# Feed-forward tail: a new split of the gelu low parts between GpSimd and the Vector engine, and the last output group stored block by block

A Trainium2 kernel in raw Bass, reviewed for correctness before it was run.

## The reference

~~~python
import numpy as np
import jax
import jax.numpy as jnp
def _softmax(x, axis=-1):
    return jax.nn.softmax(x, axis=axis)
def _gelu(x):
    return jax.nn.gelu(x, approximate=True)
def _silu(x):
    return jax.nn.silu(x)
def _sigmoid(x):
    return jax.nn.sigmoid(x)
def _layernorm(x, axis=-1, eps=1e-05):
    m = jnp.mean(x, axis=axis, keepdims=True)
    v = jnp.var(x, axis=axis, keepdims=True)
    return (x - m) / jnp.sqrt(v + eps)
def _scatter_add(tgt, idx, src, axis=0):
    return tgt.at[idx].add(src)
def _segment_sum(src, seg, n):
    return jax.ops.segment_sum(src, seg, n)
kernel_name = 'mk_adj_preln_d1_adj_r2_e80e70'
def setup_inputs(seed: int=0):
    np.random.seed(seed)
    _w = jnp.asarray
    def _rec_inputs():
        import jax
        import jax.numpy as jnp
        _gk = jax.random.key(seed)
        x = -0.0005207 + 1.001 * jax.random.normal(jax.random.fold_in(_gk, 1), (2048, 256), jnp.float32)
        _w = (1.0 + jnp.arange(2048, dtype=jnp.float32)) ** (-0.5)
        _w = _w / _w.mean()
        _pij = jnp.clip(0.00195312 * _w[:, None] * _w[None, :], 0.0, 1.0)
        _a = jax.random.uniform(jax.random.fold_in(_gk, 2), (2048, 2048)) < _pij
        adj = _a.astype(jnp.int32)
        _nm = jnp.ones((2048,), dtype=bool)
        nodemask = jnp.where(_nm, 1.0, 0.0).astype(jnp.int32)
        return (x, adj, nodemask)
    x, adj, nodemask = _rec_inputs()
    def _L0_gnn_setup():
        import jax, jax.numpy as jnp
        import numpy as np
        D = 256
        H = 8
        HD = D // H
        EPS = 1e-05
        NEG = -1e+30
        def layer_norm(x, scale, bias):
            mu = jnp.mean(x, axis=-1, keepdims=True)
            var = jnp.mean(jnp.square(x - mu), axis=-1, keepdims=True)
            return (x - mu) * jax.lax.rsqrt(var + EPS) * scale + bias
        key = jax.random.key(seed)
        ks = jax.random.split(key, 16)
        S = T = 2048
        inp = {'h_source': jax.random.normal(ks[0], (S, D), jnp.float32), 'h_target': jax.random.normal(ks[1], (T, D), jnp.float32), 'edge_mask': jax.random.randint(ks[2], (T, S), 0, 2, jnp.int32), 'source_mask': jnp.ones((S,), jnp.int32), 'target_mask': jnp.ones((T,), jnp.int32), 'ln1_scale': jnp.ones((D,), jnp.float32), 'ln1_bias': jnp.zeros((D,), jnp.float32), 'Wq': jax.random.normal(ks[3], (D, D), jnp.float32) / np.sqrt(D), 'bq': jnp.zeros((D,), jnp.float32), 'Wk': jax.random.normal(ks[4], (D, D), jnp.float32) / np.sqrt(D), 'bk': jnp.zeros((D,), jnp.float32), 'Wv': jax.random.normal(ks[5], (D, D), jnp.float32) / np.sqrt(D), 'bv': jnp.zeros((D,), jnp.float32), 'Wo': jax.random.normal(ks[6], (D, D), jnp.float32) / np.sqrt(D), 'bo': jnp.zeros((D,), jnp.float32), 'ln2_scale': jnp.ones((D,), jnp.float32), 'ln2_bias': jnp.zeros((D,), jnp.float32), 'W1': jax.random.normal(ks[7], (D, 4 * D), jnp.float32) / np.sqrt(D), 'W2': jax.random.normal(ks[8], (4 * D, D), jnp.float32) / np.sqrt(4 * D)}
        return inp
    _L0_gnn_all = _L0_gnn_setup()
    _L0_gnn_in = {k: v for k, v in _L0_gnn_all.items() if k in ('h_target', 'ln1_scale', 'ln1_bias', 'Wq', 'bq', 'Wk', 'bk', 'Wv', 'bv', 'Wo', 'bo', 'ln2_scale', 'ln2_bias', 'W1', 'W2')}
    del _L0_gnn_all
    return {'x': x, 'adj': adj, 'nodemask': nodemask, 'L0_gnn_h_target': _L0_gnn_in['h_target'], 'L0_gnn_ln1_scale': _L0_gnn_in['ln1_scale'], 'L0_gnn_ln1_bias': _L0_gnn_in['ln1_bias'], 'L0_gnn_Wq': _L0_gnn_in['Wq'], 'L0_gnn_bq': _L0_gnn_in['bq'], 'L0_gnn_Wk': _L0_gnn_in['Wk'], 'L0_gnn_bk': _L0_gnn_in['bk'], 'L0_gnn_Wv': _L0_gnn_in['Wv'], 'L0_gnn_bv': _L0_gnn_in['bv'], 'L0_gnn_Wo': _L0_gnn_in['Wo'], 'L0_gnn_bo': _L0_gnn_in['bo'], 'L0_gnn_ln2_scale': _L0_gnn_in['ln2_scale'], 'L0_gnn_ln2_bias': _L0_gnn_in['ln2_bias'], 'L0_gnn_W1': _L0_gnn_in['W1'], 'L0_gnn_W2': _L0_gnn_in['W2']}
def reference(x, adj, nodemask, L0_gnn_h_target, L0_gnn_ln1_scale, L0_gnn_ln1_bias, L0_gnn_Wq, L0_gnn_bq, L0_gnn_Wk, L0_gnn_bk, L0_gnn_Wv, L0_gnn_bv, L0_gnn_Wo, L0_gnn_bo, L0_gnn_ln2_scale, L0_gnn_ln2_bias, L0_gnn_W1, L0_gnn_W2):
    import jax
    import jax.numpy as jnp
    def _L0_gnn_ref(h_source, h_target, edge_mask, source_mask, target_mask, ln1_scale, ln1_bias, Wq, bq, Wk, bk, Wv, bv, Wo, bo, ln2_scale, ln2_bias, W1, W2):
        import jax, jax.numpy as jnp
        import numpy as np
        D = 256
        H = 8
        HD = D // H
        EPS = 1e-05
        NEG = -1e+30
        def layer_norm(x, scale, bias):
            mu = jnp.mean(x, axis=-1, keepdims=True)
            var = jnp.mean(jnp.square(x - mu), axis=-1, keepdims=True)
            return (x - mu) * jax.lax.rsqrt(var + EPS) * scale + bias
        smask = (source_mask == 1)[:, None]
        tmask = (target_mask == 1)[:, None]
        hs = layer_norm(h_source, ln1_scale, ln1_bias)
        ht = layer_norm(h_target, ln1_scale, ln1_bias)
        hs = jnp.where(smask, hs, 0.0)
        ht = jnp.where(tmask, ht, 0.0)
        T, S = (ht.shape[0], hs.shape[0])
        q = (ht @ Wq + bq).reshape(T, H, HD) / jnp.sqrt(jnp.float32(HD))
        k = (hs @ Wk + bk).reshape(S, H, HD)
        v = (hs @ Wv + bv).reshape(S, H, HD)
        logits = jnp.einsum('thd,shd->hts', q, k)
        logits = jnp.where(edge_mask[None] != 0, logits, NEG)
        probs = jax.nn.softmax(logits, axis=-1)
        ctx = jnp.einsum('hts,shd->thd', probs, v).reshape(T, D)
        attn = ctx @ Wo + bo
        attn = jnp.where(tmask, attn, 0.0)
        ht = ht + attn
        ht = layer_norm(ht, ln2_scale, ln2_bias)
        ht = jnp.where(tmask, ht, 0.0)
        ff = jax.nn.gelu(ht @ W1) @ W2
        return ht + ff
    h = jnp.maximum(_layernorm(x, axis=-1), 0.0)
    x = x + _L0_gnn_ref(h, L0_gnn_h_target, adj, nodemask, nodemask, L0_gnn_ln1_scale, L0_gnn_ln1_bias, L0_gnn_Wq, L0_gnn_bq, L0_gnn_Wk, L0_gnn_bk, L0_gnn_Wv, L0_gnn_bv, L0_gnn_Wo, L0_gnn_bo, L0_gnn_ln2_scale, L0_gnn_ln2_bias, L0_gnn_W1, L0_gnn_W2)
    return x
_drawn_inputs = setup_inputs
def setup_inputs(seed=0):
    import zlib
    import numpy as np
    out = dict(_drawn_inputs(seed))
    spreads = {'L0_gnn_ln1_scale': (1.0, 0.2),
     'L0_gnn_ln1_bias': (0.0, 0.1),
     'L0_gnn_bq': (0.0, 0.455),
     'L0_gnn_bk': (0.0, 0.8),
     'L0_gnn_bv': (0.0, 0.1),
     'L0_gnn_bo': (0.0, 0.1),
     'L0_gnn_ln2_scale': (1.0, 0.2),
     'L0_gnn_ln2_bias': (0.0, 0.1)}
    factors = {}
    for name, (base, spread) in spreads.items():
        noise = np.random.default_rng([zlib.crc32(name.encode()), seed]).standard_normal(out[name].shape)
        drawn = base * np.exp(spread * noise) if base else spread * noise
        out[name] = jnp.asarray(drawn.astype(out[name].dtype))
    for name, factor in factors.items():
        out[name] = (out[name] * factor).astype(out[name].dtype)
    return out
~~~

## The kernel before

This version passed the check below.

Parts that the change does not touch are left out, as marked.

~~~python
from contextlib import ExitStack
import concourse.bass as bass
from concourse import mybir
ALU = mybir.AluOpType
ACT = mybir.ActivationFunctionType
AX = mybir.AxisListType
F32 = mybir.dt.float32
F32R = mybir.dt.float32r
I32 = mybir.dt.int32
P = 128
N = 2048
D = 256
H = 8
HD = D // H
F = 4 * D
EPS = 1e-5
NEG = 1e30
HUGE = 3e38
QSCALE = -float(HD) ** -0.5
NB = N // P
DC = D // P
FC = F // P
GT = 512
GB = GT // P
NG = N // GT
HG = P // HD
PAIR = 2 * P
NPAIR = N // PAIR
CH = 1024
UCH = 2 * N // CH
PCH = UCH * H
PAIRS_IN_BODY = 2
BCH = PAIRS_IN_BODY * PCH
BU = PAIRS_IN_BODY * H
TRIPS = NPAIR // PAIRS_IN_BODY
EXP_LAG = 3
T_LAG = 4
PV_LAG = T_LAG + UCH
CTX_LAG = PV_LAG + UCH
SUM_LAG = CTX_LAG + UCH * (HG - 1) + 1
SUM_COPY_LAG = SUM_LAG + 1
DEN_AT = EXP_LAG + 4
SCH = UCH * HG
TURN_AT, COPY_AT, SPREAD_AT, NORM_AT, OUT_AT, MIDDLE_AT = 1, 2, 3, 4, 5, 9
PR = 4
MR = 16
CR = HG
FR = 4
POOL_LOW = (0, 2, 4)
VECTOR_LOW = tuple(f for f in range(FC) if f not in POOL_LOW)
def program(nc, x, adj, nodemask, h_target, ln1_scale, ln1_bias, Wq, bq, Wk, bk, Wv, bv, Wo, bo,
            ln2_scale, ln2_bias, W1, W2, out):
    with ExitStack() as ctx:
        def sb(name, shape, dt=F32):
            return ctx.enter_context(nc.sbuf_tensor(name, shape, dt))
        def sem(name):
            return ctx.enter_context(nc.semaphore(name))
        parts_scr = nc.dram_tensor("parts_scr", (2, 2, D, N), F32).ap()
        ctx_scr = nc.dram_tensor("ctx_scr", (D, N), F32).ap()
        ht_scr = nc.dram_tensor("ht_scr", (N, D), F32).ap()
        kst = sb("kst", [P, H, N], F32R)
        qst = sb("qst", [P, 2, H, PAIR], F32R)
        vals = sb("vals", [P, NB, D])
        prob = sb("prob", [P, PR, N])
        probT = sb("probT", [P, 2, NB, PAIR])
        mask = sb("mask", [P, 2, 2, N])
        cpart = sb("cpart", [P, CR, PAIR])
        csum = sb("csum", [P, 2, PAIR])
        cin0 = sb("cin0", [P, DC, GT])
        ident = sb("ident", [P, P])
        part_sel = sb("part_sel", [P, HD])
        head_sel_r = sb("head_sel_r", [H, D], F32R)
        minhalf = sb("minhalf", [P, MR])
        minrow = sb("minrow", [P, MR // 2])
        denhalf = sb("denhalf", [P, 2, 2, 2, H])
        den = sb("den", [P, NB, H])
        rden = sb("rden", [P, NB, H])
        half_neg = sb("half_neg", [P, GB])
        nmask_i = sb("nmask_i", [NB, P], I32)
        nmask_r = sb("nmask_r", [NB, P])
        bias_r = sb("bias_r", [2 * DC, P])
        nmaskf = sb("nmaskf", [P, NB])
        kbias = sb("kbias", [P, DC])
        qbias_s = sb("qbias_s", [P, DC])
        stats = sb("stats", [P, GB, 6])
        stats2 = sb("stats2", [P, GB, 6])
        mv = sb("mv", [P, 2, GB, 2])
        mv2 = sb("mv2", [P, 2, GB, 2])
        vareps = sb("vareps", [P, 2, GB])
        rstd = sb("rstd", [P, 2, GB])
        rstd1 = sb("rstd1", [P, 2, GB])
        nbias = sb("nbias", [P, 2, GB])
        nbias1 = sb("nbias1", [P, 2, GB])
        tmpa = sb("tmpa", [P, GB])
        tmpb = sb("tmpb", [P, GB])
        tmpc = sb("tmpc", [P, GB])
        xs = prob[:, 0:2, :].rearrange("p a (b d) -> p (a b) d", d=D)
        turned_ring = prob[:, 2, :].rearrange("p (r c n) -> p r c n", r=2, c=DC)
        spare = probT[:, 1, :, :].rearrange("p b t -> p (b t)")
        ring_f = spare[:, 0:FR * GT].rearrange("p (r n) -> p r n", r=FR)
        ofs = FR * GT
        s1_bc = spare[:, ofs:ofs + D]
        b1_bc = spare[:, ofs + D:ofs + 2 * D]
        ofs += 2 * D
        wqkv = spare[:, ofs:ofs + 3 * DC * D].rearrange("p (w c n) -> p w c n", w=3, c=DC)
        cspare = cpart[:, :, :].rearrange("p r t -> p (r t)")
        bv_bc = cspare[:, 0:D]
        head_sel = cspare[0:H, D:2 * D]
        ring_hl = mask[:, 1, :, :].rearrange("p a n -> p (a n)").bitcast(F32R).rearrange(
            "p (r s n) -> p r s n", r=FR, s=2)
        w12 = mask[:, 0, :, :]
        w12h = qst[:, :, :, :].rearrange("p b h t -> p b (h t)")
        k1 = kst[:, :, :].rearrange("p h n -> p (h n)")
        gelh, gell = (k1[:, s * FC * GT:(s + 1) * FC * GT].rearrange("p (c n) -> p c n", c=FC)
                      for s in range(2))
        ofs = 2 * FC * GT
        w12l = k1[:, ofs:ofs + 2 * FC * D].rearrange("p (w n) -> p w n", w=2)
        ofs += 2 * FC * D
        hidTh, hidTl = (k1[:, ofs + s * DC * GT:ofs + (s + 1) * DC * GT].rearrange("p (c n) -> p c n", c=DC)
                        for s in range(2))
        w1h, w1l = (w[:, 0, :].rearrange("p (c f) -> p c f", c=DC) for w in (w12h, w12l))
        w2h, w2l = (w[:, 1, :].rearrange("p (c d) -> p c d", c=FC) for w in (w12h, w12l))
        ofs += 2 * DC * GT
        rdT = k1[0:H, ofs:ofs + 4 * GT].rearrange("p (g s n) -> p g s n", g=2, s=2)
        gel = prob[:, 0:2, :].rearrange("p a (c n) -> p (a c) n", n=GT)
        htin = prob[:, 2, 0:GB * D].rearrange("p (b d) -> p b d", d=D)
        cin_rest = probT[:, :, :, :].rearrange("p b s t -> p (b s t)")[:, 0:(NG - 1) * DC * GT].rearrange(
            "p (g c n) -> p g c n", g=NG - 1, c=DC)
        cins = [cin0[:]] + [cin_rest[:, g, :, :] for g in range(NG - 1)]
        m1 = mask[:, 1, :, :].rearrange("p a n -> p (a n)")
        s2_bc = m1[:, 0:D]
        b2_bc = m1[:, D:2 * D]
        bo_bc = m1[:, 2 * D:3 * D]
        hid = m1[:, 1024:2048].rearrange("p (b d) -> p b d", d=D)
        xres = m1[:, 3072:4096].rearrange("p (b d) -> p b d", d=D)
        ht2 = vals[:, 0:2 * GB, :]
        wo = m1[:, 2048:2048 + DC * D].rearrange("p (c n) -> p c n", c=DC)
        score = [ctx.enter_context(nc.psum_tensor(f"score{i}", [P, CH], F32)) for i in range(2)]
        trA = ctx.enter_context(nc.psum_tensor("trA", [P, GT], F32))
        trB = ctx.enter_context(nc.psum_tensor("trB", [P, GT], F32))
        pv = ctx.enter_context(nc.psum_tensor("pv", [P, GT], F32))
        psum_sum = ctx.enter_context(nc.psum_tensor("psum_sum", [P, GT], F32))
        bank = [score[0][:, 0:GT], score[0][:, GT:CH], score[1][:, 0:GT], score[1][:, GT:CH],
                trA[:, :], trB[:, :], pv[:, :], psum_sum[:, :]]
        s_rows = sem("mask_and_biases_loaded")
        s_w1 = sem("ln1_loaded")
        s_w = sem("weights_loaded")
        s_ident = sem("identity_ready")
        s_rowsf = sem("mask_as_float")
        s_rowsT = sem("mask_and_biases_turned")
        s_xin = [sem(f"group_loaded{g}") for g in range(2 * NG)]
        s_adj0 = sem("adj_loaded0")
        s_adj1 = sem("adj_loaded1")
        s_psel = sem("part_selector_ready")
        s_biases = sem("biases_copied")
        s_zero = sem("constants_zeroed")
        s_const = sem("constants_ready")
        s_stat = sem("stats_taken")
        s_mv1 = sem("moments_x")
        s_mv2 = sem("moments")
        s_pc = sem("pool_small_step")
        s_r1 = sem("rstd_x_ready")
        s_r2 = sem("rstd_ready")
        s_relu = sem("relu_done")
        s_xn = sem("normalised")
        s_sc = sem("scaled")
        s_ln = sem("ln1_done")
        s_tp = sem("rows_transposed")
        s_tcD = sem("transposes_copied_vector")
        s_tcA = sem("transposes_copied_scalar")
        s_prj = sem("projected")
        s_vp = sem("values_projected")
        s_f = sem("projection_copied")
        s_hi = sem("high_part")
        s_lo = sem("low_part")
        s_ve = sem("values_copied")
        s_parts = [sem(f"parts_stored{r}") for r in range(FR)]
        s_kst = sem("keys_stacked")
        s_qst = [sem(f"queries_stacked{b}") for b in range(2)]
        s_hts = sem("targets_stored")
        s_htin = sem("targets_loaded")
        s_m0 = sem("first_mask_ready")
        s_m = sem("mask_ready")
        s_qk = sem("scores_ready")
        s_mx = sem("minimum_taken")
        s_nm = sem("minimum_of_row")
        s_exp = sem("exp_done")
        s_trA = sem("transposed_a")
        s_trB = sem("transposed_b")
        s_evA = sem("copied_a")
        s_evB = sem("copied_b")
        s_pv = sem("context_summed")
        s_ctx = sem("context_copied")
        s_sum = sem("parts_summed")
        s_sumc = sem("sums_copied")
        s_cst = [sem(f"context_stored{r}") for r in range(2)]
        s_den = sem("denominators")
        s_wol = sem("output_weights_loaded")
        s_w3 = sem("ln2_and_bias_loaded")
        s_w1l = sem("ffn_weights1_loaded")
        s_w2l = sem("ffn_weights2_loaded")
        s_w1s = sem("ffn_weights1_split")
        s_w2s = sem("ffn_weights2_split")
        s_cin = [sem(f"context_loaded{g}") for g in range(NG)]
        s_xr = sem("x_loaded")
        s_rd = sem("reciprocals")
        s_rt = sem("reciprocals_transposed")
        s_rtc = sem("reciprocals_high_part")
        s_rtl = sem("reciprocals_low_part")
        s_hsel = sem("head_selector_ready")
        s_rb = sem("reciprocals_spread")
        s_cn = sem("context_normalised")
        s_wo = sem("output_projected")
        s_h1 = sem("bias_added")
        s_h2 = sem("residual_added")
        s_st3 = sem("stats_taken3")
        s_mv3 = sem("moments3")
        s_p3 = sem("pool_small_step3")
        s_r3 = sem("rstd3_ready")
        s_n1 = sem("centred3")
        s_n2 = sem("ln2_affine")
        s_n3 = sem("ln2_masked")
        s_t3 = sem("ln2_transposed")
        s_c3 = sem("ln2_high_part")
        s_c3l = sem("ln2_low_part")
        s_f1 = sem("ffn1_done")
        s_g = sem("gelu_done")
        s_gl = sem("gelu_low_part_vector")
        s_glp = sem("gelu_low_part_pool")
        s_f2 = sem("ffn2_done")
        s_y1 = sem("ffn_added")
        s_y2 = sem("x_added")
        s_out = sem("out_stored")
        def rows(a, g):
            return a.rearrange("(b p) d -> p b d", p=P)[:, g * GB:(g + 1) * GB, :]
        def wait(eng, s, value):
            if isinstance(value, int) and value <= 0:
                return
            eng.wait_ge(s, value)
        block = ctx.enter_context(nc.Block())
        STEPS = [("t", 0)] + [("s", g) for g in range(NG)] + [("t", g) for g in range(1, NG)]
        SLOTS = NG
        SOURCES = [k for k, (kind, _) in enumerate(STEPS) if kind == "s"]
        LAST_SOURCE = SOURCES[-1]
        def is_source(k):
            return STEPS[k][0] == "s"
        def sources_until(k):
            return sum(1 for j in SOURCES if j <= k)
        def targets_until(k):
            return k + 1 - sources_until(k)
        def tokens(k):
            return xs[:, k % SLOTS * GB:(k % SLOTS + 1) * GB, :]
        def turned(k):
            return turned_ring[:, k % 2, :, :]
        def slot_uses(r, s):
            return len([q for q in range(s) if q % FR == r])
        QUADRANTS = {1: (0, 1, 0, 1), 0: (0, 0, 1, 1)}
        def load_adj(sp, pair, s):
            b = 0 if s is s_adj0 else 1
            sp.dma_start(
                mask[:, b, :, :].bitcast(I32),
                adj[bass.ds(pair * PAIR, PAIR), :].rearrange("(b p) n -> p b n", p=P)).then_inc(s, 16)
        def load_queries(sp, pair, b):
            for quad in range(4):
                sp.dma_start(
                    qst[HD * quad:HD * (quad + 1), b, :, :].bitcast(F32),
                    parts_scr[0, QUADRANTS[0][quad], :, bass.ds(pair * PAIR, PAIR)].rearrange(
                        "(h d) n -> d h n", d=HD)).then_inc(s_qst[b], 16)
        @block.sync
        def _(sp):
            def load_rows(k):
                kind, g = STEPS[k]
                sp.dma_start(tokens(k), rows(x if kind == "s" else h_target, g)).then_inc(s_xin[k], 16)
            load_rows(0)
            load_rows(1)
            sp.dma_start(nmask_i[:], nodemask.rearrange("(b p) -> b p", p=P)).then_inc(s_rows, 16)
            sp.dma_start(bias_r[0:DC, :], bq.rearrange("(c p) -> c p", p=P)).then_inc(s_rows, 16)
            sp.dma_start(bias_r[DC:2 * DC, :], bk.rearrange("(c p) -> c p", p=P)).then_inc(s_rows, 16)
            sp.dma_start(s1_bc, ln1_scale.rearrange("(a d) -> a d", a=1).to_broadcast([P, D])).then_inc(s_w1, 16)
            sp.dma_start(b1_bc, ln1_bias.rearrange("(a d) -> a d", a=1).to_broadcast([P, D])).then_inc(s_w1, 16)
            load_rows(2)
            for j, w in enumerate((Wq, Wk, Wv)):
                sp.dma_start(wqkv[:, j, :, :], w.rearrange("(c p) n -> p c n", p=P)).then_inc(s_w, 16)
            sp.dma_start(bv_bc, bv.rearrange("(a d) -> a d", a=1).to_broadcast([P, D])).then_inc(s_w, 16)
            load_rows(3)
            load_adj(sp, 0, s_adj0)
            def stack_keys(k):
                for s in range(k * DC, (k + 1) * DC):
                    sp.wait_ge(s_parts[s % FR], 16 * slot_uses(s % FR, s + 1))
                at = STEPS[k][1] * GT
                for quad in range(4):
                    sp.dma_start(
                        kst[HD * quad:HD * (quad + 1), :, at:at + GT].bitcast(F32),
                        parts_scr[1, QUADRANTS[1][quad], :, at:at + GT].rearrange(
                            "(h d) n -> d h n", d=HD)).then_inc(s_kst, 16)
            for s in range(len(STEPS) * DC):
                k, c = s // DC, s % DC
                kind, g = STEPS[k]
                which = 1 if kind == "s" else 0
                if c == 0:
                    if kind == "t":
                        sp.wait_ge(s_ln, GB * (k + 1))
                        sp.dma_start(rows(ht_scr, g), tokens(k)).then_inc(s_hts, 16)
                    if k + SLOTS < len(STEPS):
                        sp.wait_ge(s_tp, DC * (k + 1))
                        if kind == "t":
                            sp.wait_ge(s_hts, 16 * targets_until(k))
                        load_rows(k + SLOTS)
                sp.wait_ge(s_lo, s + 1)
                sp.wait_ge(s_hi, s + 1)
                sp.dma_start(
                    parts_scr[which, :, c * P:(c + 1) * P, g * GT:(g + 1) * GT].rearrange("s p n -> p s n"),
                    ring_hl[:, s % FR, :, :].bitcast(F32)).then_inc(s_parts[s % FR], 16)
                if c == DC - 1 and k >= 1 and is_source(k - 1):
                    stack_keys(k - 1)
                if c == DC - 1 and k == LAST_SOURCE + 1:
                    load_queries(sp, 0, 0)
            for r in range(FR):
                sp.wait_ge(s_parts[r], 16 * slot_uses(r, len(STEPS) * DC))
            load_adj(sp, 1, s_adj1)
            load_queries(sp, 1, 1)
            def store(i, v):
                p, c = v // DC, v % DC
                pair = i * PAIRS_IN_BODY + p
                sp.wait_ge(s_sumc, i * (BU // HG) + v + 1)
                sp.nop(nofuse=True)
                sp.dma_start(ctx_scr[c * P:(c + 1) * P, bass.ds(pair * PAIR, PAIR)],
                             csum[:, v % 2, :]).then_inc(s_cst[v % 2], 16)
            def refill(i, p):
                pair = i * PAIRS_IN_BODY + p
                sp.wait_ge(s_mx, pair * PCH + PCH)
                sp.nop(nofuse=True)
                load_adj(sp, pair + 2, (s_adj0, s_adj1)[p])
                sp.wait_ge(s_qk, pair * PCH + PCH)
                sp.nop(nofuse=True)
                load_queries(sp, pair + 2, p)
            def body(i, first, last):
                for p in range(PAIRS_IN_BODY):
                    if not (first and p == 0):
                        store(i, DC * p - 1)
                    store(i, DC * p)
                    if not last:
                        refill(i, p)
            body(0, True, False)
            with sp.Fori(1, TRIPS - 1) as i:
                body(i, False, False)
            body(TRIPS - 1, False, True)
            def load_context(g):
                sp.dma_start(cins[g], ctx_scr[:, g * GT:(g + 1) * GT].rearrange("(c p) n -> p c n", p=P)
                             ).then_inc(s_cin[g], 16)
            for r in range(2):
                sp.wait_ge(s_cst[r], 16 * (NPAIR * DC // 2 - 1))
            load_context(0)
            sp.wait_ge(s_mx, (NPAIR - 1) * PCH)
            for j, (w, s) in enumerate(((W1, s_w1l), (W2, s_w2l))):
                sp.dma_start(w12[:, j, :].rearrange("p (c f) -> p c f", f=w.shape[1]),
                             w.rearrange("(c p) f -> p c f", p=P)).then_inc(s, 16)
            sp.wait_ge(s_mx, NPAIR * PCH)
            sp.dma_start(wo, Wo.rearrange("(c p) n -> p c n", p=P)).then_inc(s_wol, 16)
            for dst, v in ((s2_bc, ln2_scale), (b2_bc, ln2_bias), (bo_bc, bo)):
                sp.dma_start(dst, v.rearrange("(a d) -> a d", a=1).to_broadcast([P, D])).then_inc(s_w3, 16)
            sp.wait_ge(s_trB, NPAIR * PCH)
            sp.dma_start(htin, rows(ht_scr, 0)).then_inc(s_htin, 16)
            sp.wait_ge(s_pv, NPAIR * H)
            for g in range(1, NG - 1):
                load_context(g)
            store(TRIPS, -1)
            for r in range(2):
                sp.wait_ge(s_cst[r], 16 * (NPAIR * DC // 2))
            load_context(NG - 1)
            for g in range(NG):
                if g >= 1:
                    sp.wait_ge(s_out, 16 * g)
                sp.dma_start(xres, rows(x, g)).then_inc(s_xr, 16)
                if g + 1 < NG:
                    sp.wait_ge(s_h2, GB * (g + 1))
                    sp.dma_start(htin, rows(ht_scr, g + 1)).then_inc(s_htin, 16)
                sp.wait_ge(s_y2, GB * (g + 1))
                sp.dma_start(rows(out, g), xres).then_inc(s_out, 16)
            sp.wait_ge(s_out, 16 * NG)
        @block.gpsimd
        def _(pool):
            pool.memset(ident[:], 0.0).then_inc(s_zero, 1)
            pool.memset(head_sel, 0.0).then_inc(s_zero, 1)
            pool.memset(half_neg[:], -0.5).then_inc(s_const, 1)
            pool.wait_ge(s_zero, 1)
            pool.affine_select(out=ident[:], in_=ident[:], compare_op=ALU.not_equal, fill=1.0, base=0,
                               pattern=[[-1, P]], channel_multiplier=1).then_inc(s_ident, 1)
            pool.wait_ge(s_rows, 16 * 3)
            pool.tensor_scalar(nmask_r[:], nmask_i[:], 1.0, None, ALU.is_equal).then_inc(s_rowsf, 1)
            pool.wait_ge(s_zero, 2)
            pool.affine_select(out=head_sel.rearrange("h (g d) -> h g d", d=HD),
                               in_=head_sel.rearrange("h (g d) -> h g d", d=HD),
                               compare_op=ALU.not_equal, fill=1.0, base=0,
                               pattern=[[-1, H], [0, HD]], channel_multiplier=1).then_inc(s_const, 1)
            pool.wait_ge(s_const, 1)
            PIECES = 16
            step = [0]
            def small(ins):
                step[0] += 1
                ins.then_inc(s_pc, 1)
                pool.wait_ge(s_pc, step[0])
            def root(var, b, dst):
                small(pool.tensor_scalar(vareps[:, b, :], var, EPS, None, ALU.add))
                small(pool.tensor_tensor(dst, vareps[:, b, :], half_neg[:], ALU.pow))
            def norm_x(k):
                b, n = k % 2, sources_until(k)
                pool.wait_ge(s_mv1, GB * n)
                if n > 2:
                    pool.wait_ge(s_relu, GB * (n - 2))
                root(mv[:, b, :, 1], b, rstd1[:, b, :])
                small(pool.tensor_tensor(tmpa[:], mv[:, b, :, 0], rstd1[:, b, :], ALU.mult))
                pool.tensor_scalar(nbias1[:, b, :], tmpa[:], -1.0, None, ALU.mult).then_inc(s_r1, 1)
            def norm(k):
                b, g = k % 2, STEPS[k][1]
                pool.wait_ge(s_mv2, GB * (k + 1))
                if k >= 2:
                    pool.wait_ge(s_xn, GB * (k - 1))
                if k == 0:
                    pool.wait_ge(s_rowsT, 2)
                root(mv2[:, b, :, 1], b, tmpb[:])
                small(pool.tensor_tensor(rstd[:, b, :], tmpb[:], nmaskf[:, g * GB:(g + 1) * GB], ALU.mult))
                small(pool.tensor_tensor(tmpc[:], mv2[:, b, :, 0], rstd[:, b, :], ALU.mult))
                pool.tensor_scalar(nbias[:, b, :], tmpc[:], -1.0, None, ALU.mult).then_inc(s_r2, 1)
            def scale(k):
                if k == 0:
                    pool.wait_ge(s_w1, 32)
                for j in range(GB):
                    pool.wait_ge(s_xn, GB * k + j + 1)
                    t = tokens(k)[:, j, :]
                    pool.tensor_tensor(t, t, s1_bc, ALU.mult).then_inc(s_sc, 1)
            def convert(b, k, s, count):
                w = 2 * N // PIECES
                a = mask[:, b, :, :].rearrange("p a n -> p (a n)")[:, k * w:(k + 1) * w]
                pool.wait_ge(s, count)
                pool.nop(nofuse=True)
                pool.tensor_scalar(a, a.bitcast(I32), 0.0, NEG, ALU.is_equal, ALU.mult).then_inc(s_m, 1)
            for st in range(len(STEPS) + 1):
                if st < len(STEPS) and is_source(st):
                    norm_x(st)
                if 0 <= st - 1:
                    norm(st - 1)
                if 0 <= st - 1:
                    scale(st - 1)
            def body(i, last):
                for t in range(BCH // 2):
                    p, j = t // (PCH // 2), t % (PCH // 2)
                    pp = (p - 1) % 2
                    fresh = not (last and p == 1)
                    pool.wait_ge(s_mx, i * BCH + 2 * t + 2)
                    if t >= MR // 2 or not (isinstance(i, int) and i == 0):
                        pool.wait_ge(s_exp, i * BCH + 2 * t - MR + 2)
                    pool.nop(nofuse=True)
                    pool.tensor_scalar(minrow[:, t % (MR // 2):t % (MR // 2) + 1],
                                       minhalf[:, 2 * t % MR:2 * t % MR + 1],
                                       minhalf[:, (2 * t + 1) % MR:(2 * t + 1) % MR + 1], None,
                                       ALU.min).then_inc(s_nm, 1)
                    if fresh and 5 <= j < 5 + PIECES // 2:
                        load = 16 * (i + 2) if p == 1 else 16 * (i + 1)
                        for k in (2 * (j - 5), 2 * (j - 5) + 1):
                            convert(pp, k, (s_adj0, s_adj1)[pp], load)
            body(0, False)
            with pool.Fori(1, TRIPS - 1) as i:
                body(i, False)
            body(TRIPS - 1, True)
            def norm3(g):
                b = g % 2
                pool.wait_ge(s_mv3, GB * (g + 1))
                small3(pool.tensor_scalar(vareps[:, b, :], mv[:, b, :, 1], EPS, None, ALU.add))
                if g >= 2:
                    pool.wait_ge(s_n2, GB * (g - 1))
                pool.tensor_tensor(rstd[:, b, :], vareps[:, b, :], half_neg[:], ALU.pow).then_inc(s_r3, 1)
            step3 = [0]
            def small3(ins):
                step3[0] += 1
                ins.then_inc(s_p3, 1)
                pool.wait_ge(s_p3, step3[0])
            def add_x(g):
                for j in range(GB):
                    pool.wait_ge(s_y1, GB * g + j + 1)
                    pool.wait_ge(s_xr, 16 * (g + 1))
                    pool.tensor_tensor(xres[:, j, :], xres[:, j, :], ht2[:, g % 2 * GB + j, :], ALU.add).then_inc(s_y2, 1)
            def low_weights(j, s):
                pool.wait_ge(s, 1)
                pool.tensor_tensor(w12l[:, j, :], w12[:, j, :], w12h[:, j, :].bitcast(F32),
                                   ALU.subtract).then_inc(s, 1)
            def gelu_low(g):
                for f in POOL_LOW:
                    pool.wait_ge(s_g, 2 * (FC * g + f + 1))
                    pool.tensor_tensor(gell[:, f, :], gel[:, f, :], gelh[:, f, :].bitcast(F32),
                                       ALU.subtract).then_inc(s_glp, 1)
            low_weights(0, s_w1s)
            norm3(0)
            low_weights(1, s_w2s)
            for g in range(NG):
                gelu_low(g)
                if g + 1 < NG:
                    norm3(g + 1)
                add_x(g)
        @block.scalar
        def _(act):
            act.wait_ge(s_rowsT, 1)
            act.activation(qbias_s[:], bank[7][:, NB:NB + DC], ACT.Copy, scale=QSCALE).then_inc(s_biases, 1)
            act.activation(kbias[:], bank[7][:, NB + DC:NB + 2 * DC], ACT.Copy).then_inc(s_biases, 1)
            def relu(k):
                b, n = k % 2, sources_until(k)
                act.wait_ge(s_r1, n)
                for j in range(GB):
                    t = tokens(k)[:, j, :]
                    act.activation(t, t, ACT.Relu, bias=nbias1[:, b, j:j + 1],
                                   scale=rstd1[:, b, j:j + 1]).then_inc(s_relu, 1)
            def normalise(k):
                b = k % 2
                act.wait_ge(s_r2, k + 1)
                for j in range(GB):
                    t = tokens(k)[:, j, :]
                    act.activation(t, t, ACT.Identity, bias=nbias[:, b, j:j + 1],
                                   scale=rstd[:, b, j:j + 1]).then_inc(s_xn, 1)
            def copy_turned(k):
                act.wait_ge(s_tp, DC * k + 2)
                if k >= 2:
                    act.wait_ge(s_prj, DC * (k - 1))
                    wait(act, s_vp, GB * sources_until(k - 2))
                act.activation(turned(k)[:, 1, :], bank[1], ACT.Copy).then_inc(s_tcA, 1)
            def copy_projected(k):
                for c in range(DC):
                    s = k * DC + c
                    act.wait_ge(s_prj, s + 1)
                    if s >= FR:
                        act.wait_ge(s_lo, s - FR + 1)
                    keys = is_source(k)
                    if s == 0:
                        act.wait_ge(s_biases, 2)
                    act.activation(ring_f[:, s % FR, :], bank[2 + s % 2], ACT.Identity,
                                   bias=(kbias if keys else qbias_s)[:, c:c + 1],
                                   scale=1.0 if keys else QSCALE).then_inc(s_f, 1)
                for c in range(DC):
                    s = k * DC + c
                    act.wait_ge(s_f, s + 1)
                    if s >= FR:
                        act.wait_ge(s_parts[s % FR], 16 * (s // FR))
                    act.activation(ring_hl[:, s % FR, 0, :], ring_f[:, s % FR, :],
                                   ACT.Copy).then_inc(s_hi, 1)
            for st in range(len(STEPS) + 4):
                if 0 <= st - 3 < len(STEPS):
                    copy_turned(st - 3)
                if st < len(STEPS) and is_source(st):
                    relu(st)
                if 0 <= st - 3 < len(STEPS):
                    copy_projected(st - 3)
                if 0 <= st - 1 < len(STEPS):
                    normalise(st - 1)
            def exps(i, m):
                t, half = m // 2, m % 2
                p, c, h = m // PCH, (m % UCH) // 2, m // UCH % H
                wait(act, s_nm, i * (BCH // 2) + t + 1)
                wait(act, s_mx, i * BCH + 2 * t + 2)
                a = prob[:, (t + PR // 2) % PR, half * CH:(half + 1) * CH]
                if m % PCH == 0:
                    wait(act, s_den, i * PAIRS_IN_BODY + p - 1)
                act.activation(a, a, ACT.Exp, bias=minrow[:, t % (MR // 2):t % (MR // 2) + 1], scale=-1.0,
                               accum_out=denhalf[:, p % 2, half, c, h:h + 1]).then_inc(s_exp, 1)
            def copy_b(i, m):
                u, c, half = m // UCH, (m % UCH) // 2, m % 2
                wait(act, s_trB, i * BCH + m + 1)
                if m % UCH == 0:
                    wait(act, s_pv, i * BU + u - 1)
                act.activation(
                    probT[:, u % 2, half * 8 + 4:half * 8 + 8, c * P:(c + 1) * P],
                    trB[:].rearrange("p (s t) -> p s t", t=P), ACT.Copy).then_inc(s_evB, 1)
            def copy_context(i, u):
                wait(act, s_pv, i * BU + u + 1)
                if u % HG == 0:
                    wait(act, s_sum, i * (BU // HG) + u // HG)
                act.activation(cpart[:, u % CR, :], pv[:, 0:PAIR], ACT.Copy).then_inc(s_ctx, 1)
            def slice_(i, n, first, over):
                def lagging(lag):
                    return not (first and n < lag) and not (over and n >= lag)
                if n % UCH == 0 and lagging(CTX_LAG):
                    copy_context(i, (n - CTX_LAG) // UCH)
# ... lines 581 to 604 left out
            def mask3(g):
                for j in range(GB):
                    act.wait_ge(s_n2, GB * g + j + 1)
                    if g >= 2:
                        act.wait_ge(s_y2, GB * (g - 1))
                    act.activation(ht2[:, g % 2 * GB + j, :], hid[:, j, :], ACT.Copy,
                                   scale=nmaskf[:, g * GB + j:g * GB + j + 1]).then_inc(s_n3, 1)
# ... lines 612 to 635 left out
        def _(dve):
# ... lines 637 to 834 left out
            def gelu_low(g, f):
                if g >= 0 and f not in POOL_LOW:
                    dve.wait_ge(s_g, 2 * (FC * g + f + 1))
                    dve.tensor_tensor(gell[:, f, :], gel[:, f, :],
# ... lines 839 to 871 left out
        def _(pe):
# ... lines 873 to 1047 left out
            def ffn2(g, js):
# ... lines 1049 to 1052 left out
                for j in js:
                    if GB * g + j >= 2:
                        pe.wait_ge(s_y1, GB * g + j - 1)
                    for f in range(FC):
                        if j == 0:
                            if f in POOL_LOW:
                                pe.wait_ge(s_glp, len(POOL_LOW) * g + POOL_LOW.index(f) + 1)
                            else:
                                pe.wait_ge(s_gl, len(VECTOR_LOW) * g + VECTOR_LOW.index(f) + 1)
# ... lines 1062 to 1083 left out
_INS = ["x", "adj", "nodemask", "L0_gnn_h_target", "L0_gnn_ln1_scale", "L0_gnn_ln1_bias",
        "L0_gnn_Wq", "L0_gnn_bq", "L0_gnn_Wk", "L0_gnn_bk", "L0_gnn_Wv", "L0_gnn_bv", "L0_gnn_Wo",
        "L0_gnn_bo", "L0_gnn_ln2_scale", "L0_gnn_ln2_bias", "L0_gnn_W1", "L0_gnn_W2"]
def kernel(**inputs):
# ... lines 1088 to 1092 left out
    for name in _INS:
        a = np.ascontiguousarray(inputs[name])
        arrays[f"in_{name}"] = a
        args.append(nc.dram_tensor(f"in_{name}", a.shape, mybir.dt.from_np(a.dtype), kind="ExternalInput").ap())
    out = nc.dram_tensor("out_0", (N, D), F32, kind="ExternalOutput").ap()
# ... lines 1098 to 1101 left out
~~~

## The change

The second feed-forward matmul uses gelu activations split into a high and a low part, and the low-part subtraction is shared between GpSimd and the Vector engine. The change leaves GpSimd with two of the eight chunks, 1 and 3, so the Vector engine makes chunk 0 and the matmul need not wait at its start for GpSimd to finish the previous group's residual add. It also splits the final group's output store into one DMA per 128-row block, each sent once its block is added, so that the closing transfer overlaps the last additions.

~~~diff
--- before.py
+++ after.py
@@ -45,9 +45,9 @@
 PR = 4
 MR = 16
 CR = HG
 FR = 4
-POOL_LOW = (0, 2, 4)
+POOL_LOW = (1, 3)
 VECTOR_LOW = tuple(f for f in range(FC) if f not in POOL_LOW)
 def program(nc, x, adj, nodemask, h_target, ln1_scale, ln1_bias, Wq, bq, Wk, bk, Wv, bv, Wo, bo,
             ln2_scale, ln2_bias, W1, W2, out):
     with ExitStack() as ctx:
@@ -374,11 +374,15 @@
                 sp.dma_start(xres, rows(x, g)).then_inc(s_xr, 16)
                 if g + 1 < NG:
                     sp.wait_ge(s_h2, GB * (g + 1))
                     sp.dma_start(htin, rows(ht_scr, g + 1)).then_inc(s_htin, 16)
-                sp.wait_ge(s_y2, GB * (g + 1))
-                sp.dma_start(rows(out, g), xres).then_inc(s_out, 16)
-            sp.wait_ge(s_out, 16 * NG)
+                if g + 1 < NG:
+                    sp.wait_ge(s_y2, GB * (g + 1))
+                    sp.dma_start(rows(out, g), xres).then_inc(s_out, 16)
+            for j in range(GB):
+                sp.wait_ge(s_y2, GB * (NG - 1) + j + 1)
+                sp.dma_start(rows(out, NG - 1)[:, j, :], xres[:, j, :]).then_inc(s_out, 16)
+            sp.wait_ge(s_out, 16 * (NG - 1 + GB))
         @block.gpsimd
         def _(pool):
             pool.memset(ident[:], 0.0).then_inc(s_zero, 1)
             pool.memset(head_sel, 0.0).then_inc(s_zero, 1)
~~~

## The check

The check is the build for the chip, then a run in the instruction-level simulator with its race detector on. The run must end, and the outputs must be finite and agree with the reference within bounds. The ways it can end:

A. it passes
B. a data race: two accesses to the same memory (SBUF, PSUM or DRAM) that nothing orders, a PSUM bank conflict among them
C. a semaphore race: a wait that different increments can meet, or an increment or clear that is not ordered with a wait and can change what the wait sees
D. deadlock or hang: instructions wait on each other for ever, whether the build finds the cycle, the simulator stops, or the run times out
E. NaN or inf turns up in an output or on the way
F. wrong values: finite, but they differ from the reference by more than the check allows
G. a read of memory that was never written or still holds another tile's data, or an access out of bounds
H. the build refuses the kernel: no space, an operand or instruction that the hardware rules do not allow, or a check of the builder such as low-precision accumulation
I. the chip stops the program with an error

## The review, before the run

**Output store, counts.** NG = 4 and GB = 4. Groups 0 to 2 still store whole, adding 16 each to `s_out`, which gives 48. The guard `if g >= 1: sp.wait_ge(s_out, 16 * g)` asks for 16, 32 and 48. All three are met by whole-group stores before any per-block store is issued. The four block stores add 64, for 112 in total. The last wait is `16 * (NG - 1 + GB)` = 112, so only the full sum meets it. Four DMAs share a semaphore in flight, but no intermediate value is waited on, so early engine completions cannot mislead a wait.

**Output store, data.** `add_x` increments `s_y2` once per block, in order on one engine. The wait `GB * (NG - 1) + j + 1` asks for 13 to 16, which is exactly when `xres[:, j, :]` of group 3 is written. GpSimd may be writing block j+1 while block j is read, but these are disjoint 1 KiB ranges of each partition. Destination rows are disjoint too. Nothing reloads `xres` after group 3. Both sides of each DMA are [128, 256] with a contiguous last dimension.

**Loop order on SP.** At g = 3 the loop waits for 48, loads `xres`, and skips both the `htin` reload and the store. `add_x(3)` needs `s_xr` = 64, which that load supplies. There is no cycle.

**Low-part counts.** `VECTOR_LOW` becomes (0, 2, 4, 5, 6, 7). GpSimd increments `s_glp` twice per group and PE waits for 2g+1 at f=1 and 2g+2 at f=3. The Vector engine increments `s_gl` six times per group and PE waits for 6g+1 to 6g+6 in ascending f. Both sides derive from the same tuples, and the Vector engine filters with `f not in POOL_LOW`. Every chunk therefore has one writer and one matching wait, provided that the hidden loop calls `gelu_low` for every f in order, as the filter implies.

**Inputs to each subtraction.** Both engines wait for `s_g >= 2 * (FC * g + f + 1)`, the same formula for any f. Moving a chunk between engines leaves its order behind the gelu and the high part unchanged.

**Reuse of `gel`, `gelh`, `gell`.** PE waits for all eight low parts at j = 0, so completion of `ffn2` for a group covers every low-part read on either engine. The Scalar gelu of the next group must already wait for PE because of `gelh`. `gell` is overwritten only after `s_g` of the new group, whichever engine writes it.

**Lost ordering edges.** GpSimd now reaches only chunk 3 of the gelu before `norm3(g + 1)`, where before it reached chunk 4. `norm3` has its own `s_mv3` and `s_n2` waits, and `add_x` has `s_y1` and `s_xr`. PE no longer waits on `s_glp` before f=0. That matmul needs `w2l`, which has its own `s_w2s` increment. Its PSUM reuse is guarded by `s_y1`, and GpSimd cannot touch PSUM.

**Deadlock.** GpSimd waits for strictly less than before. The Vector engine gains waits for chunks 0, 2 and 4. This is the place that deserves the least trust, because its slot order is not shown. A cycle would need work that gelu 0, 2 or 4 depends on to sit after that call but before the next chunk's call. Chunk 1 already required both halves of the ln2 output, and chunks 3 and 5 already waited on either side of chunk 4. The `g >= 0` guard fits a regular per-f slot loop, which makes such a cycle unlikely.

**Numerics and build.** The subtraction is the same with the same dtypes, and the Vector engine already writes `gell` this way for other chunks. No new allocation appears, and integer indexing of rearranged views is already used elsewhere.

Chances: A 87%, B 4%, C 2%, D 4%, E 0.5%, F 1%, G 0.5%, H 0.5%, I 0.5%.

Forecast: A

## The result

The version passed the check.

## Which parts matter

Each of these was run through the same check:

- the change without its part at lines 49 to 49 (from `POOL_LOW = (0, 2, 4)`) of the kernel before: passed the check
- the change without its part at lines 378 to 380 (from `sp.wait_ge(s_y2, GB * (g + 1))`) of the kernel before: passed the check

## Why

The change does two separate things, and each run with one part left out also passed. Neither part depends on the other.

**Block stores read finished data.** GpSimd writes `xres[:, j, :]` in `add_x` and increments `s_y2` once per block, in order. For the last group SP waits on `GB * (NG - 1) + j + 1`, which is 13, 14, 15 and 16. Each value is reached only when block j of group 3 has been added. GpSimd may be writing block j+1 at that moment, but that is a different 1 KiB range of each partition. A wait of `GB * (NG - 1) + j` would have let SP read a block before its add (not run).

**Counts on `s_out`.** Groups 0 to 2 still store whole and add 48. The reload guard `sp.wait_ge(s_out, 16 * g)` asks for 16, 32 and 48, and in code order the block stores come after all of them. The four block stores add 64, and the last wait is `16 * (NG - 1 + GB)`, which is 112. Only the full sum meets it. The old value `16 * NG` is 64, which 16 of the later 64 increments would have met with stores still in flight (not run).

**One producer and one wait per chunk.** `VECTOR_LOW` is derived from `POOL_LOW`, so it becomes (0, 2, 4, 5, 6, 7). The matmul's waits use `len` and `index` of the same tuples. They ask for 2g+1 and 2g+2 on `s_glp`, and 6g+1 to 6g+6 on `s_gl`. A count written as a literal 3 or 5 would not have followed the move.

**Reuse of `gell` by GpSimd.** Chunks 1 and 3 are now written by GpSimd. In its code `add_x(g)` stands before `gelu_low(g + 1)` and waits for `s_y1` of every block of group g, the semaphore named `ffn_added`. `gelu_low` also waits on `s_g` of the new group. For chunks 0, 2 and 4, now on the Vector engine, the printed order is the `s_g` wait. What holds the gelu behind the previous matmul lies in lines left out.

**A transitive edge that went away.** GpSimd runs `low_weights(1, s_w2s)` before `gelu_low(0)`. While chunk 0 belonged to GpSimd, the matmul's first `s_glp` wait also implied that `w2l` was written. Now the first wait, at f = 0, is on `s_gl`, which in the printed lines implies nothing about `w2l`. The low-part write waits for 1 on `s_w2s` and then increments it, and a wait that counts this later increment, before the first use of `w2l`, would close the gap. That wait would be in the lines left out of `ffn2` or before it. The race detector found nothing in the full change, so some order holds in this program.

**No cycle.** GpSimd's last gelu wait in a group moves from chunk 4 to chunk 3. The Vector engine gains waits for chunks 0, 2 and 4, and its slot order is not printed. The pass shows that the run ends, but not which of those lines keeps it free of a cycle.

## On a chip

The pass says nothing about whether the earlier stores or the new split save time on a chip. The Trainium skill's SBUF page says that a Vector instruction with two SBUF inputs and a GpSimd instruction that reads SBUF can block each other, so the balance between the two engines has to be measured there.

## The review in hindsight

The forecast was right. The deciding steps were the arithmetic on `s_out` (48 + 64 = 112, with the guards at 16, 32 and 48 met before any block store) and the remark that "Both sides derive from the same tuples". Those close the two places where the change could most easily have gone wrong.

Some steps rest on lines that are not printed. On the reuse of `gell` the review says that the gelu "must already wait for PE because of `gelh`", which is inferred from unprinted lines. For the chunks that moved to GpSimd, printed code gives a further reason: `add_x(g)` waits for all of `s_y1` of group g and stands before `gelu_low(g + 1)`. That `s_y1` follows the matmul is itself taken from its name, since its increment is not printed.

The review did see that PE loses its `s_glp` wait before f=0 and pointed to `s_w2s`. The increment it cites is not itself an order, since a wait on the PE side is also needed and is not printed.

## What to carry to other kernels

When work moves from one engine to another, look for buffers that were ordered only through the old engine's semaphore, such as something it wrote earlier in its own program, and find the wait that still covers them. When one DMA is split into several on the same semaphore, recompute the final wait as the full sum: the Trainium skill's DMA page says that the 16 increments of a DMA arrive separately, so partial totals can mix several transfers. Counts derived from the same tuple on both sides follow such a move, provided that the producer still increments in that tuple's order, so check that order too.
